# A change to a kernel

A Trainium2 kernel in raw Bass for eight cores. Each change is traced through the code before it is run; then its result is given, and at the end why.

## The inputs

From the reference program:

~~~python
kernel_name = 'mk_decoder_postln_d2_seqx_r8_44b737'
~~~

The reference program's inputs, by name, type and shape, before any split over the cores:

~~~text
x: float32 [32, 64, 256]
ctx_1024: float32 [32, 64, 128]
mask_BxS2_bf1: bool [32, 64]
L0_attn_Wq: float32 [256, 256]
L0_attn_Wk: float32 [16, 256]
L0_attn_Wv: float32 [16, 256]
L0_attn_Wo: float32 [256, 256]
L0_xattn_Wq: float32 [256, 2048]
L0_xattn_Wk: float32 [128, 2048]
L0_xattn_Wv: float32 [128, 2048]
L0_xattn_Wo: float32 [2048, 256]
L0_xattn_gq: float32 [128]
L0_xattn_gk: float32 [128]
L0_ffn_w_gate: int8 [256, 1024]
L0_ffn_w_up: int8 [256, 1024]
L0_ffn_w_down: int8 [1024, 256]
L0_ffn_s_gate: float32 [1024]
L0_ffn_s_up: float32 [1024]
L0_ffn_s_down: float32 [256]
L1_attn_Wq_c: float32 [256, 64]
L1_attn_Wq_up: float32 [64, 2048]
L1_attn_Wk: float32 [256, 128]
L1_attn_Wv: float32 [256, 128]
L1_attn_W_comp: float32 [4096, 128]
L1_attn_q_norm_w: float32 [128]
L1_attn_k_norm_w: float32 [128]
L1_attn_sink: float32 [16]
L1_attn_Wg: float32 [4, 512, 256]
L1_attn_Wo: float32 [1024, 256]
L1_xattn_Wq: float32 [256, 2048]
L1_xattn_Wk: float32 [128, 1024]
L1_xattn_Wv: float32 [128, 1024]
L1_xattn_Wo: float32 [2048, 256]
L1_ffn_wq_gate: int32 [704, 256]
L1_ffn_s_gate: float32 [704]
L1_ffn_wq_up: int32 [704, 256]
L1_ffn_s_up: float32 [704]
L1_ffn_wq_down: int32 [256, 704]
L1_ffn_s_down: float32 [256]
~~~

## The kernel

This version passes the check below. Parts that the changes do not touch are left out, as marked.

~~~python
from contextlib import ExitStack
import concourse.bass as bass
from concourse import mybir
F32 = mybir.dt.float32
BF16 = mybir.dt.bfloat16
F32R = mybir.dt.float32r
I32 = mybir.dt.int32
I8 = mybir.dt.int8
U8 = mybir.dt.uint8
ALU = mybir.AluOpType
ACT = mybir.ActivationFunctionType
AX = mybir.AxisListType
NCORES = 8
P = 128
B, T, D = 32, 64, 256
CB = B // NCORES
CN = CB * T
NT = CN // P
KD = D // P
H, HD = 16, 128
NP = H // 2
NU = H // 4
KV = 8
# ... lines 24 to 26 left out
LN_EPS = 1e-5
FF0 = 1024 // P
FF1_SIZES = [128] * 5 + [64]
FF1N = 704
FF1P = 6 * P
KEY_BANK = {("kt0", 2): 4, ("kt0", 3): 5, ("kt0", 6): 4, ("kt0", 7): 5}
def step_order():
    both = (0, 1)
    early = [("k0", i) for i in range(8)] + [("va0", i) for i in range(8)] + [("kt0", 0), ("kt0", 1)]
    turned1, valued1 = (lambda g: [("vt1", g)]), (lambda g: [("v1", p, j) for p in (2 * g, 2 * g + 1) for j in both])
    late = [("kt0", i) for i in range(2, 6)] + [("q0", 0), ("kt0", 6), ("q0", 1), ("kt0", 7)] + [("q0", i) for i in range(2, NP)]
# ... lines 38 to 53 stand in the diff
        at[name] = (n, b, uses[b])
    return steps, at
STEPS, STEP_AT = step_order()
BY_TILE = (0, 3, 4, 5)
NORMS = [sum(NT if n in BY_TILE else 1 for n in range(L)) for L in range(6)]
LAST_Q1 = max((n for n in STEPS if STEP_AT[n][1] == 0), key=STEPS.index)
LAST_V1 = {b: max((n for n in STEPS if n[0] == "v1" and STEP_AT[n][1] == b), key=STEPS.index) for b in (0, 1, 7)}
class Order:
    def __init__(self, eng, sem):
        self.eng, self.sem, self.n = eng, sem, 0
    def count(self, ins):
        ins.then_inc(self.sem, 1)
        self.n += 1
        return self.n
    def then(self, ins):
        self.eng.wait_ge(self.sem, self.count(ins))
def build(nc, a, out):
    ctx = ExitStack()
    step_no = {name: n for name, (n, _, _) in STEP_AT.items()}
    with ctx:
        def sb(name, shape, dt=F32):
            return ctx.enter_context(nc.sbuf_tensor(name, shape, dt))
        def sem(name):
            return ctx.enter_context(nc.semaphore(name))
# ... lines 78 to 81 left out
        def view(region, at, *shape):
# ... lines 83 to 85 left out
            v = region[:, at:at + n]
# ... lines 87 to 100 left out
        early = sb("early", [P, 456])
        late = sb("late", [P, 828])
# ... lines 103 to 106 left out
        OT = sb("OT", [P, 2048])
# ... lines 108 to 132 left out
        ps = ctx.enter_context(nc.psum_tensor("ps", [P, 8, 512], F32))
        XT, a0k_w, a0v_w = view(first, 0, KD, CN), view(first, 512, KD, P), view(first, 768, KD, 16)
        ident, causal, headmask, ctxT = view(early, 0, P), view(early, P, T), view(early, 192, 8), view(early, 200, CN)
        keep, blockmask, cols = view(late, 0, T), view(late, 64, NB), view(late, 68, 40)
        cos1, sin1, turn1 = view(late, 108, T), view(late, 172, T)[0:64], view(late, 236, T)
        sd0, sd1, sinkB = view(late, 300, D), view(late, 556, D), view(late, 812, H)
# ... lines 139 to 145 left out
        x1v_w, x1o_w, x1k_w, up_w = view(S1, 0, KV, HD), view(S1, 1024, H, D), view(S1, 5120, KV, HD), view(S1, 6144, NU, 4, P)
# ... lines 147 to 151 left out
        kraw, qT = view(S5, 0, NT, H, HD), view(S5, 0, H, CN)
# ... lines 153 to 163 left out
        rotA, rotB = view(S7, 1808, 2, 2 * CN), view(S7, 2832, 2, 2 * CN)
# ... lines 165 to 170 left out
        SQ1 = OT[:].rearrange("p (s i a m) -> p s i a m", s=2, i=2, a=2)
# ... lines 172 to 181 left out
        x_hi, x_lo = (r[:, 0:KD * CN].rearrange("p (k n) -> p k n", k=KD) for r in (HI, LO))
        f1_raw = [f1_f32[:, 1408 * j:1408 * (j + 1)].rearrange("p (k n) -> p k n", n=FF1N) for j in range(2)]
        f1_parts = ((f1d, f1_f32[:, 2816:4096].rearrange("p (j n) -> p j n", n=D), slice(0, P), (slice(0, 5), slice(None))),
                    (f1d, f1_tail[0:64], slice(0, 64), (5, slice(None))),
                    (f1g, f1_raw[0], slice(0, P), (slice(None), slice(0, FF1N))),
                    (f1u, f1_raw[1], slice(0, P), (slice(None), slice(0, FF1N))))
        h_hi, h_lo = (r[:, KD * CN:2 * KD * CN].rearrange("p (k n) -> p k n", k=2) for r in (HI, LO))
        (d_x, d_first, d_early, d_a0, d_a0o, d_xv, d_xq, d_const, d_f0, d_l1, d_l1o, d_up, d_comp, d_x1, d_kw, d_x1q, d_f1, d_ck, d_out) = (
            sem("d_" + n) for n in ("x", "first", "early", "a0", "a0o", "xv", "xq", "const", "f0", "l1", "l1o", "up", "comp", "x1", "kw",
                                    "x1q", "f1", "ck", "out"))
        d_xk, d_xo = [sem(f"d_xk{i}") for i in range(3)], [sem(f"d_xo{i}") for i in range(2)]
# ... lines 193 to 199 stand in the diff
        y_done, y_read, ln_var, ln_log, ln_std, ln_done = (sem(n) for n in ("y_done", "y_read", "ln_var", "ln_log", "ln_std", "ln_done"))
        a0_w, a0_qmm, a0_kmm, a0_vmm, a0_q, a0_k, a0_vbd, a0_kbd = (
# ... lines 202 to 208 stand in the diff
        f_xhi, f_xlo, f_mm, f_silu, f_hid, f_hhi, f_hlo, f_down = (
            [sem(f"f{i}_{n}") for i in range(2)] for n in ("xhi", "xlo", "mm", "silu", "hid", "hhi", "hlo", "down"))
        (l_qcmm, l_qc, l_kmm, l_kcp, l_ckmm, l_cksum, l_ksq, l_ksum, l_kln, l_krs, l_keys, l_ckss, l_ckln, l_ckrs, l_ckv, l_ckT) = (
            sem("l_" + n) for n in ("qcmm", "qc", "kmm", "kcp", "ckmm", "cksum", "ksq", "ksum", "kln", "krs", "keys", "ckss", "ckln",
                                    "ckrs", "ckv", "ckT"))
        class Unit:
            s_done = s_free = z_ready = tanh = exp = cz = cexp = p_ready = t_done = pt_ready = v_done = ot_a = ot_v = o_done = None
        def unit(n, *more):
            U = Unit()
            U.s_done, U.s_free, U.exp, U.p_ready, U.t_done, U.pt_ready, U.o_done = (
                sem(f"{n}_{w}") for w in ("s_done", "s_free", "exp", "p_ready", "t_done", "pt_ready", "o_done"))
            return U, [sem(f"{n}_{w}") for w in more]
# ... lines 221 to 223 left out
        U4, _ = unit("xa1")
# ... lines 225 to 228 left out
        def bank(i, n=512):
            return ps[:, i, 0:n]
        def step_bank(*step):
            return STEP_AT[step][1]
        def wait_copied(eng, *step):
            _, b, use = STEP_AT[step]
            eng.wait_ge(step_free[b], use)
# ... lines 236 to 241 left out
        def _(sp):
# ... lines 243 to 245 left out
            load(early[:], a["early"], d_early)
# ... lines 247 to 255 left out
            load(late[:], a["late"], d_const)
# ... lines 257 to 261 left out
            sp.wait_ge(step_mm, step_no["va0", 7] + 1)
# ... lines 263 to 266 left out
            sp.wait_ge(step_mm, step_no["q0", NP - 1] + 1)
# ... lines 268 to 275 left out
            sp.wait_ge(step_mm, step_no["v1", NP - 1, 1] + 1)
# ... lines 277 to 286 left out
        def _(g):
# ... lines 288 to 293 left out
            for i, rows in ((0, slice(0, 64)), (1, slice(64, P))):
                g.memset(picks[rows, i, 3:4], 1.0).then_inc(const_g, 1)
                g.memset(picks[rows, 1 - i, 19:20], 1.0).then_inc(const_g, 1)
# ... lines 297 to 308 left out
                g.tensor_tensor(ksq[:, i, :], raw, raw, ALU.mult).then_inc(k_sq, 1)
            g.wait_ge(d_f0, 16)
            def first_weights(cuts):
                for c in cuts:
                    cut = slice(768 * c, 768 * c + 768)
                    g.tensor_copy(W0[:, cut], raw0.bitcast(I8)[:, cut]).then_inc(f0_cvt, 1)
            first_weights(range(3))
            g.wait_ge(k_rs, 1)
            for i in range(8):
                t, q = i % 2, i // 2
                raw = kraw[:, t, 4 * q:4 * q + 4, :]
# ... lines 320 to 325 stand in the diff
                g.tensor_tensor(x1q_lo[:, :, cut], x1q_w[:, :, cut], x1q_hi[:, :, cut].bitcast(F32), ALU.subtract).then_inc(q1_wlo, 1)
            g.wait_ge(f1_int, 5)
            for n in range(2):
                w, src, p, at = f1_parts[n]
                scale = sd1.unsqueeze(1).broadcast_to([P, 5, D]) if n == 0 else sd1[0:64]
                g.tensor_tensor(src, src, scale, ALU.mult).then_inc(f1_scaled, 1)
            for n, (w, src, p, at) in enumerate(f1_parts):
                g.wait_ge(f1_hi, n + 1)
                lo, hi = w[1][(p,) + at], w[0][(p,) + at].bitcast(F32)
                if n >= 2:
                    for k in range(KD):
# ... lines 337 to 345 left out
        def _(pe):
            mm = pe.matmul
            issued = []
            def step(*name):
# ... lines 350 to 352 left out
                _, b, use = STEP_AT[name]
                if use >= 2:
                    pe.wait_ge(step_free[b], use - 1)
# ... lines 356 to 364 left out
            def cross_keys0(i):
# ... lines 366 to 371 left out
                mm(bank(b), ctxT[:, t * P:(t + 1) * P], xk_w[:, q * 512:(q + 1) * 512], start=True, stop=True).then_inc(step_mm, 1)
            def cross_keysT0(i):
# ... lines 374 to 378 left out
                last.then_inc(step_mm, 1)
            def values_turned(vt, slot, kv_w):
# ... lines 381 to 383 left out
                last.then_inc(step_mm, 1)
            def values_out(vo, p, half, o_w, slot, shared):
                b = step(vo, p, half)
                wait_copied(pe, "vt" + vo[1], slot)
                for j in range(2):
                    for l in range(2):
                        s = 2 * half + j
                        x = VT[:, slot % 2, (p % 2 if shared else l) * CN + s * T:(p % 2 if shared else l) * CN + (s + 1) * T]
                        last = mm(ps[64 * l:64 * l + 64, b, j * D:(j + 1) * D], x, o_w[:, 2 * p + l, :], start=True, stop=True,
                                  skip_group_check=True)
                last.then_inc(step_mm, 1)
            def values0(i):
                at = step("va0", i)
# ... lines 397 to 400 left out
                for l in range(2):
                    last = mm(ps[:, at, l * D:(l + 1) * D], xv_w[:, 2 * i + l, :], xo_w[:, 2 * i + l, :], start=True, stop=True,
                              skip_group_check=True)
                last.then_inc(step_mm, 1)
            def turned1(gr):
                if gr == 0:
                    pe.wait_ge(d_x1, 16)
                values_turned("vt1", gr, x1v_w)
            def values1_pair(p):
                for half in range(2):
                    values_out("v1", p, half, x1o_w, p // 2, True)
            def keys1(i):
# ... lines 413 to 415 left out
                last.then_inc(step_mm, 1)
            def queries(name, i, w, between=None):
# ... lines 418 to 421 left out
                    h = 2 * i + l
                    for k in range(KD):
                        last = mm(ps[:, b, l * CN:(l + 1) * CN], w[:, k, h * HD:(h + 1) * HD], XT[:, k, :], start=k == 0, stop=k == 1,
                                  skip_group_check=True)
                last.then_inc(step_mm, 1)
            def square_sums(u):
                first, last_, b = ((0, 1, scale_bank(0)), (2, 3, scale_bank(1)))[u // 2]
                pe.wait_ge(q_sq, 2 * u + 2)
                for g in range(4):
                    last = mm(ps[32 * g:32 * g + 32, b, 0:CN], pick[:, 32 - u:64 - u], SQ[:, u % 2, g, :], start=u == first, stop=u == last_,
                              skip_group_check=True)
# ... lines 433 to 439 stand in the diff
                for i in range(2):
                    for a in range(2):
                        g = 2 * i + a
                        last = mm(ps[32 * g:32 * g + 32, scale_bank(2), 0:CN], picks[:, i, 3 - u:35 - u], SQ1[:, u % 2, i, a, :],
                                  start=u == 0, stop=u == NU - 1, skip_group_check=True)
                last.then_inc(q_sum, 1)
            def query_scales(n):
                pe.wait_ge(r_row, n + 1)
                for t in range(NT):
                    last = pe.transpose(ps[:, scale_bank(n), t * P:(t + 1) * P], rrows[n][:, t * P:(t + 1) * P], ident)
                last.then_inc(r_T, 1)
            def score(U, u, b, w, keys, masked=False):
                if masked:
                    mm(bank(b), identb[:], vmaskb[:].rearrange("p q t l k -> p (q t l k)"), start=True, stop=False, skip_group_check=True)
                for q in range(2):
                    for t in range(NT):
                        for l in range(2):
                            h = 4 * u + 2 * q + l
                            for j in range(2):
# ... lines 459 to 463 left out
                                last = mm(o, qT[:, h, s * T:(s + 1) * T], keys(h, s), start=not masked, stop=True, skip_group_check=True)
# ... lines 465 to 473 left out
            def weigh0(u):
                pe.wait_ge(U1.pt_ready, u + 1)
                at = [step("w0", u, l) for l in range(2)]
                if u == 0:
                    pe.wait_ge(d_ctxk, 16)
                for t in range(NT):
                    for j in range(2):
                        for l in range(2):
                            rows = slice(64 * l, 64 * l + 64)
                            o = ps[:, at[l], :].rearrange("p (q t j m) -> p q t j m", q=2, t=NT, j=2)[:, :, t, j, :]
                            last = mm(o, ctxk[rows, 2 * t + j, :], PTx[rows, u % 2, :, t, j * T:(j + 1) * T], start=True, stop=True,
                                      skip_group_check=True)
                            if (t, j) == (1, 1):
                                last.then_inc(step_mm, 1)
# ... lines 488 to 528 left out
            def score0(u):
# ... lines 530 to 537 left out
                mm(bank(4 + u % 2), identb[:], causalb[:].rearrange("p h k -> p (h k)"), start=True, stop=False, skip_group_check=True)
# ... lines 539 to 619 left out
            for i in range(NP):
                queries("q0", i, xq_w, (lambda: query_scales(0)) if i == 5 else None)
# ... lines 622 to 636 left out
            query_scales(1)
# ... lines 638 to 652 left out
            values_out("v1", 1, 0, x1o_w, 0, True)
            wait_copied(pe, "vt1", 1)
            transposes(2)
            values_out("v1", 1, 1, x1o_w, 0, True)
# ... lines 657 to 696 left out
            values_out("v1", 3, 0, x1o_w, 1, True)
            transposes(3)
            values_out("v1", 3, 1, x1o_w, 1, True)
            pe.wait_ge(xt_ready, 2)
            pe.wait_ge(d_l1, 16)
            for k in range(KD):
                for j in range(2):
                    last = mm(ps[64 * j:64 * j + 64, 2, 0:CN], cq_w[:, k, :], XT[:, k, :], start=k == 0, stop=k == 1, skip_group_check=True)
            last.then_inc(l_qcmm, 1)
            for k in range(KD):
                last = mm(ps[:, 3, 0:CN], k1_w[:, k, :], XT[:, k, :], start=k == 0, stop=k == 1)
# ... lines 708 to 714 stand in the diff
                if u == 1:
                    wait_copied(pe, "qr", NU - 1)
                    wait_copied(pe, "qp", NU - 1)
                if u >= 2:
                    pe.wait_ge(U3.s_free, u)
                score(U3, u, score_bank3(u), W1, lambda h, s: (keysT, keysS)[h // 2 % 2][:, s, :])
            def compressed():
                pe.wait_ge(d_comp, 16)
                for n in range(4 * KD):
                    m4, k = divmod(n, KD)
# ... lines 725 to 729 left out
            def values3():
                at = step("va", 0)
                for b, k in ((0, 0), (1, 0), (0, 1), (1, 1), (2, 0), (3, 0), (2, 1), (3, 1)):
                    last = mm(ps[64 * (b % 2):64 * (b % 2) + 64, at, b // 2 * P:(b // 2 + 1) * P], XT[:, k, b * T:(b + 1) * T],
                              v1_w[:, k, :], start=k == 0, stop=k == 1, skip_group_check=True)
                last.then_inc(step_mm, 1)
            def rope_pair(u):
                qr, qp = step("qr", u), step("qp", u)
                if u == 1:
                    pe.wait_ge(l_cksum, 1)
                for a in range(2):
                    first = mm(ps[:, qr, a * CN:(a + 1) * CN], up_w[0:64, u, a, :], qcT[0:64, :], start=True, stop=True, skip_group_check=True)
                    second = mm(ps[:, qp, a * CN:(a + 1) * CN], up_w[64:P, u, a, :], qcT[64:P, :], start=True, stop=True, skip_group_check=True)
                first.then_inc(step_mm, 1)
                second.then_inc(step_mm, 1)
            def plain(u):
                qn = step("qn", u)
                if u == 1:
                    pe.wait_ge(l_kcp, 1)
                for a in range(2):
                    last = mm(ps[:, qn, a * CN:(a + 1) * CN], up_w[0:64, u, 2 + a, :], qcT[0:64, :], start=True, stop=True, skip_group_check=True)
                last.then_inc(step_mm, 1)
            compressed()
            pe.wait_ge(l_qc, 1)
            pe.wait_ge(d_up, 16)
            rope_pair(0)
            plain(0)
            pe.wait_ge(l_ksq, 1)
            mm(ps[:, 2, 0:CN], ones[:], l1k, start=True, stop=True).then_inc(l_ksum, 1)
            rope_pair(1)
            plain(1)
# ... lines 761 to 766 stand in the diff
            turned_sums(1)
# ... lines 768 to 774 stand in the diff
            score3(1)
            values3()
            def group_product(u):
                pe.wait_ge(U3.ot_v, u + 1)
                pe.wait_ge(U3.ot_a, u + 1)
                if u == 0:
                    pe.wait_ge(d_l1o, 16)
                    pe.wait_ge(r_rq, 3)
                    wait_copied(pe, *LAST_V1[7])
                else:
                    pe.wait_ge(g_cp, u)
                for half in range(KD):
                    for h in range(4):
                        last = mm(ps[:, 7, half * CN:(half + 1) * CN], wg_w[:, 4 * u + h, half * P:(half + 1) * P], OTu[:, u % 2, :, h, :],
                                  start=h == 0, stop=h == 3, skip_group_check=True)
                last.then_inc(g_mm, 1)
            def project(u):
# ... lines 792 to 797 stand in the diff
                            last = mm((Yp[:, 0, :], Y3p)[t], VT[:, u % 2, half * CN + t * P:half * CN + (t + 1) * P],
                                      wo_w[:, KD * u + half, :], start=t == 1 and half == 0, stop=half == KD - 1, skip_group_check=True)
                        last.then_inc((y3_done, y_done)[t], 1)
                    return
                for half in range(KD):
                    for t in range(NT):
                        last = mm(Yp[:, t, :], VT[:, u % 2, half * CN + t * P:half * CN + (t + 1) * P], wo_w[:, KD * u + half, :],
                                  start=u == 0 and half == 0 and t == 0, stop=u == NU - 2 and half == KD - 1 and t == 1, skip_group_check=True)
                last.then_inc(U3.o_done, 1)
            values_out("v1", 4, 1, x1o_w, 2, True)
            values_out("v1", 5, 0, x1o_w, 2, True)
            turned1(3)
            values_out("v1", 5, 1, x1o_w, 2, True)
            for u in range(NU):
# ... lines 812 to 823 left out
                if u == 0:
                    pe.wait_ge(d_ck, 16 * CB)
                    wait_copied(pe, "va", 0)
                    wait_copied(pe, *LAST_V1[0])
                    wait_copied(pe, *LAST_V1[1])
                for t in range(NT):
                    for j in range(2):
                        o = bank(t).rearrange("p (q l m) -> p q l m", q=2, l=2)[:, :, :, j * T:(j + 1) * T]
# ... lines 832 to 853 left out
            for i in range(NP):
# ... lines 855 to 867 left out
                last.then_inc(step_mm, 1)
# ... lines 869 to 895 left out
        def _(act):
            act_ = act.activation
            def step_copy(dst, step):
                n, b, _ = STEP_AT[step]
                act.wait_ge(step_mm, n + 1)
                act_(dst, bank(b), ACT.Copy).then_inc(step_free[b], 1)
            def xt_copy(n):
                act.wait_ge(xt_psum, n)
                act_(XT.rearrange("p k n -> p (k n)"), bank(7), ACT.Copy).then_inc(xt_ready, 1)
# ... lines 905 to 910 left out
                act.wait_ge(ln_var, NORMS[L] + n + 1)
                act_(std[:, t:t + 1], mv[:, t, 1:2], ACT.Ln, bias=eps5).then_inc(ln_log, 1)
                act.wait_ge(ln_log, NORMS[L] + n + 1)
                act_(rstd[:, t:t + 1], std[:, t:t + 1], ACT.Exp, scale=-0.5).then_inc(ln_std, 1)
            def values_copy(vo, p, half):
                step_copy(VO[:, p, 2 * half:2 * half + 2, :].rearrange("p b n -> p (b n)"), (vo, p, half))
            def q_scales(n, scale, bias):
                act.wait_ge(q_sum, (NU // 2, NU)[n])
                act_(rrows[n], ps[:, scale_bank(n), 0:CN], ACT.Ln, scale=scale, bias=bias).then_inc(r_ln, 1)
                act.wait_ge(r_ln, n + 1)
                act_(rrows[n], rrows[n], ACT.Exp, scale=-0.5).then_inc(r_row, 1)
            def turned_scales():
                act.wait_ge(q_sum, 2 * NU)
                act_(rrows[2], ps[:, scale_bank(2), 0:CN], ACT.Copy).then_inc(r_row, 1)
                act.wait_ge(r_rq, 3)
                act_(rq[:], rq[:], ACT.Ln, bias=eps6b).then_inc(r_ln, 1)
                act.wait_ge(r_ln, 3)
                act_(rq[:], rq[:], ACT.Exp, scale=-0.5).then_inc(r_scale, 1)
            act.preload_act_table_set("natural_log_exp_and_others")
            def exp0(u):
                act.wait_ge(U0.s_free, u + 1)
                act_(e0[:, u % 2, :], e0[:, u % 2, :], ACT.Exp, scale=0.25).then_inc(U0.exp, 1)
            def raw_keys(i):
                t, q = i % 2, i // 2
                step_copy(kraw[:, t, 4 * q:4 * q + 4, :].rearrange("p h n -> p (h n)"), ("k0", i))
            raw_keys(1)
            raw_keys(3)
            act.wait_ge(a0_qmm, 1)
            act_(q0T.rearrange("p a n -> p (a n)"), bank(5), ACT.Copy).then_inc(a0_q, 1)
# ... lines 940 to 945 left out
            def turned0(u):
# ... lines 947 to 949 left out
                act_(PT0, bank(3), ACT.Copy).then_inc(U0.pt_ready, 1)
# ... lines 951 to 971 left out
            def turned_keys(i):
                n, b, _ = STEP_AT["kt0", i]
                act.wait_ge(step_mm, n + 1)
                act_(kT0[:, 2 * i:2 * i + 2, :].rearrange("p h n -> p (h n)"), bank(b), ACT.Copy, scale=gqk_c).then_inc(step_free[b], 1)
# ... lines 976 to 982 left out
            def squares(i):
                u, half = divmod(i, 2)
                wait_copied(act, "q0", i)
                if u >= 2:
                    act.wait_ge(q_sum, u - 1)
                act_(SQ[:, u % 2, 2 * half:2 * half + 2, :], qT[:, 2 * i:2 * i + 2, :], ACT.Square).then_inc(q_sq, 1)
# ... lines 989 to 991 left out
            def turned_pairs(U, u):
                act.wait_ge(U.t_done, u + 1)
                if u >= 2 and U is U1:
                    act.wait_ge(step_mm, step_no["w0", u - 2, 1] + 1)
                elif u >= 2:
                    act.wait_ge(U.o_done, u - 1)
                act_(PTx[:, u % 2].rearrange("p q t m -> p (q t m)"), bank(2 + u % 2), ACT.Copy).then_inc(U.pt_ready, 1)
            def turned1(gr):
                step_copy(VT[:, gr % 2, :], ("vt1", gr))
# ... lines 1001 to 1006 left out
            last_n, last_b, _ = STEP_AT["q0", NP - 1]
            act.wait_ge(step_mm, last_n + 1)
            act.wait_ge(q_sum, NU - 2)
            act_(SQ[:, 1, 2:4, :].rearrange("p h n -> p (h n)"), bank(last_b), ACT.Square).then_inc(q_sq, 1)
            step_copy(qT[:, H - 2:H, :].rearrange("p h n -> p (h n)"), ("q0", NP - 1))
# ... lines 1012 to 1030 left out
            values_copy("v1", 0, 0)
            ln_rstd(1)
            values_copy("v1", 0, 1)
            def ffn(i, sg, xt_no, L):
# ... lines 1035 to 1041 left out
                act_(x_hi.rearrange("p k n -> p (k n)"), bank(7), ACT.Copy).then_inc(f_xhi[i], 1)
                if i == 0:
                    values_copy("v1", 1, 1)
# ... lines 1045 to 1060 left out
            values_copy("v1", 2, 0)
            ln_rstd(2)
            values_copy("v1", 2, 1)
            xt_copy(3)
            values_copy("v1", 3, 1)
            act.wait_ge(l_qcmm, 1)
            act_(qcT, ps[:, 2, 0:CN], ACT.Copy).then_inc(l_qc, 1)
            def plain_copy(u):
                n, b, _ = STEP_AT["qn", u]
                act.wait_ge(step_mm, n + 1)
                for q, rows in ((0, slice(64, P)), (1, slice(0, 64))):
                    h = 4 * u + 2 * q
                    act_(qT[rows, h:h + 2, :].rearrange("p h n -> p (h n)"), ps[rows, b, :], ACT.Copy).then_inc(plain_done, 1)
                if u >= 2:
                    act.wait_ge(q_sum, NU + u - 1)
                act_(SQ1[:, u % 2, 1].rearrange("p a m -> p (a m)"), bank(b), ACT.Square).then_inc(step_free[b], 1)
            def turned_squares(u):
                _, b, _ = STEP_AT["qr", u]
                act.wait_ge(rot_read, u + 1)
                act_(SQ1[:, u % 2, 0].rearrange("p a m -> p (a m)"), bank(b), ACT.Square).then_inc(step_free[b], 1)
            act.wait_ge(l_kcp, 1)
            act_(l1k, ps[:, 3, 0:CN], ACT.Square).then_inc(l_ksq, 1)
            plain_copy(0)
            turned_squares(0)
            act.wait_ge(l_cksum, 1)
            act_(ckv, ckt, ACT.Square, accum_out=cks[:, 0:1]).then_inc(l_ckss, 1)
            act.wait_ge(l_ckss, 1)
            act_(cks[:, 1:2], cks[:, 0:1], ACT.Ln, scale=1.0 / HD, bias=eps6[0:16]).then_inc(l_ckln, 1)
            act.wait_ge(l_ckln, 1)
            act_(cks[:, 2:3], cks[:, 1:2], ACT.Exp, scale=-0.5).then_inc(l_ckrs, 1)
            act.wait_ge(const_v, 2)
            act_(sinkexp8[:], sinkexp8[:], ACT.Exp).then_inc(const_a, 1)
            act.wait_ge(l_ksum, 1)
# ... lines 1094 to 1102 stand in the diff
            def exp3(u, beside=None):
                act.wait_ge(U3.s_free, u + 1)
                sw = E[:, u % 2, :, 0:T]
                act_(sw, sw, ACT.Tanh, scale=1.0 / 50.0).then_inc(U3.tanh, 1)
                act.wait_ge(U3.tanh, u + 1)
                for q in range(2):
                    for l in range(2):
                        h = 4 * u + 2 * q + l
                        x = E[:, u % 2, 4 * q:4 * q + 4, 0:T].rearrange("p (t l) k -> p l t k", l=2)[:, l]
                        act_(x, x, ACT.Exp, scale=50.0, bias=sinkneg[:, h:h + 1]).then_inc(U3.exp, 1)
                if beside:
                    beside()
                act.wait_ge(U3.cz, u + 1)
                act_(cb[:, u % 2], cb[:, u % 2], ACT.Exp).then_inc(U3.cexp, 1)
            def first_values():
                values_copy("v1", 5, 0)
                turned1(3)
            exp3(0)
            values_copy("v1", 4, 1)
            exp3(1, first_values)
            for u in range(NU):
# ... lines 1124 to 1127 left out
                if u == 0:
                    values_copy("v1", 6, 0)
                    values_copy("v1", 7, 0)
                    values_copy("v1", 7, 1)
# ... lines 1132 to 1134 left out
                act_(OTu[:, u % 2, 1].rearrange("p h m -> p (h m)"), bank(1), ACT.Copy).then_inc(U3.ot_a, 1)
                if u + 2 < NU:
                    exp3(u + 2)
                if u == 0:
                    act.wait_ge(d_x1q, 16)
                    act.wait_ge(rope_done, NP)
                    act.wait_ge(d_ck, 16 * CB)
                cut = slice(512 * u, 512 * u + 512)
# ... lines 1143 to 1157 left out
            act_(x_hi.rearrange("p k n -> p (k n)"), bank(7), ACT.Copy).then_inc(q1_xhi, 1)
            turned_keys1(3)
            def ffn1_high(n):
# ... lines 1161 to 1163 left out
                w, src, p, at = f1_parts[n]
                act_(w[0][(p,) + at], src, ACT.Copy).then_inc(f1_hi, 1)
            for i in range(NP):
                step_copy(qT[:, 2 * i:2 * i + 2, :].rearrange("p h n -> p (h n)"), ("q1", i))
# ... lines 1168 to 1185 left out
        def _(v):
            order = Order(v, v_own)
            tt, ts_, red = v.tensor_tensor, v.tensor_scalar, v.tensor_reduce
            def layer_norm(L, scale_row=None):
                v.wait_ge(y_done, L + 1)
                if scale_row is None:
                    tt(Y[:], Yp, X[:], ALU.add).then_inc(y_read, 1)
# ... lines 1193 to 1195 left out
                if scale_row is not None:
                    order.then(tt(Y[:], Y[:], X[:], ALU.add))
# ... lines 1198 to 1214 left out
            def last_tile_apart(L, done, apart):
                v.wait_ge(done, 1)
                order.then(tt(Y[:, 0, :], Yp[:, 0, :], X[:, 0, :], ALU.add))
                partly = order.count(tt(Y[:, 1, :], Yp[:, 1, :], X[:, 1, :], ALU.add))
# ... lines 1219 to 1221 left out
                tt(Y[:, 1, :], apart, Y[:, 1, :], ALU.add).then_inc(y_read, 1)
# ... lines 1223 to 1241 left out
            def step_wait(step):
                v.wait_ge(step_mm, step_no[step] + 1)
                return step_bank(*step)
            def values_copy(vo, p, half):
                b = step_wait((vo, p, half))
                v.tensor_copy(VO[:, p, 2 * half:2 * half + 2, :].rearrange("p b n -> p (b n)"), bank(b)).then_inc(step_free[b], 1)
# ... lines 1248 to 1255 left out
            v.tensor_copy(k0T, bank(2, CN)).then_inc(a0_k, 1)
            v.wait_ge(a0_vmm, 1)
            v.wait_ge(const_g, 2)
            for j in range(2):
                cp = v.tensor_copy(v0bd[64 * j:64 * j + 64, :, 16 * j:16 * j + 16],
                                   ps[64 * j:64 * j + 64, 3, 0:CB * 32].rearrange("p (b n) -> p b n", n=32)[:, :, 16 * j:16 * j + 16])
                if j == 0:
                    order.then(cp)
            cp.then_inc(a0_vbd, 1)
            def raw_keys(i):
                t, q = i % 2, i // 2
                b = step_wait(("k0", i))
                v.tensor_copy(kraw[:, t, 4 * q:4 * q + 4, :].rearrange("p h n -> p (h n)"), bank(b)).then_inc(step_free[b], 1)
            def key_sums(i):
                t, q = i % 2, i // 2
                v.wait_ge(k_sq, i + 1)
                red(kss[:, t, 4 * q:4 * q + 4], ksq[:, i, :].rearrange("p (h n) -> p h n", n=HD), AX.X, ALU.add).then_inc(k_red, 1)
            def front0(u):
                e = e0[:, u % 2, :].rearrange("p (h k) -> p h k", k=T)
                s = bank(4 + u % 2).rearrange("p (h k) -> p h k", k=T)
# ... lines 1276 to 1282 left out
            def masks():
                order.then(ts_(vmaskb[:, 0, :, 0, :], vmask8[:], -1.0, 1e30, ALU.add, ALU.mult))
# ... lines 1285 to 1287 left out
            def sinks():
                order.then(ts_(sinkneg[:], sinkB, 0.0, -1.0, ALU.max, ALU.mult))
                order.then(tt(sinkexp[:], sinkB, sinkneg[:], ALU.add))
                for t in range(NT):
                    pick_t = lambda x: x[:].rearrange("p u (q t l) -> p (u q) t l", q=2, t=NT)[:, :, t, :]
                    order.then(v.tensor_copy(pick_t(sink8), sinkB.rearrange("p (q l) -> p q l", l=2)))
                    cp = v.tensor_copy(pick_t(sinkexp8), sinkexp[:].rearrange("p (q l) -> p q l", l=2))
                    if t < NT - 1:
                        order.then(cp)
                cp.then_inc(const_v, 1)
            def divide0(u):
                e = e0[:, u % 2, :].rearrange("p (h k) -> p h k", k=T)
                v.wait_ge(U0.exp, u + 1)
                order.then(red(sm[:], e, AX.X, ALU.add))
# ... lines 1302 to 1308 left out
            tt(a0q_w[:, 0:KD, :], a0q_w[:, 0:KD, :], a0q_w[:, KD:2 * KD, :], ALU.add).then_inc(a0_w, 1)
# ... lines 1310 to 1318 left out
            def weighed0(u):
# ... lines 1320 to 1322 left out
                v.tensor_copy(OT0[:, u % 2, :], bank(2, P)).then_inc(U0.ot_v, 1)
# ... lines 1324 to 1336 left out
            tt(Y[:, 0, :], Yp[:, 0, :], X[:, 0, :], ALU.add).then_inc(y0_read, 1)
# ... lines 1338 to 1342 left out
            def turned_keys(i):
                b = step_wait(("kt0", i))
                v.tensor_scalar(kT0[:, 2 * i:2 * i + 2, :].rearrange("p h n -> p (h n)"), bank(b), gqk_c, None,
                                ALU.mult).then_inc(step_free[b], 1)
            v.wait_ge(y_done, 1)
            tt(Y[:, 1, :], Yp[:, 1, :], X[:, 1, :], ALU.add).then_inc(y_read, 1)
# ... lines 1349 to 1353 left out
            def softmax_max(U, u, beside=None):
                e, s = E64[:, u % 2], bank(4 + u % 2).rearrange("p (g k) -> p g k", k=T)
# ... lines 1356 to 1367 left out
            def softmax_divide(U, u, masked=False):
                e = E64[:, u % 2]
                v.wait_ge(U.exp, u + 1)
                order.then(red(sm[:], e, AX.X, ALU.add))
# ... lines 1372 to 1376 left out
            def query_scales(n):
                units = (slice(0, NU // 2), slice(NU // 2, NU))[n]
                v.wait_ge(r_T, n + 1)
                for t in range(NT):
                    cp = v.tensor_copy(rq[:].rearrange("p u (q t l) -> p u q t l", q=2, t=NT)[:, units, :, t, :],
                                       ps[:, scale_bank(n), t * P:(t + 1) * P].rearrange("p (q l r) -> p r q l", q=2, l=2)[:, units])
                    if t == 0:
                        order.then(cp)
                cp.then_inc(r_rq, 1)
                v.wait_ge(r_rq, n + 1)
            def turned_sums():
                v.wait_ge(r_T, 3)
                for t in range(NT):
                    parts = ps[:, scale_bank(2), t * P:(t + 1) * P].rearrange("p (i l q r) -> p r q l i", i=2, l=2, q=2)[:, 0:NU]
                    added = red(rq[:].rearrange("p u (q t l) -> p u q t l", q=2, t=NT)[:, :, :, t, :], parts, AX.X, ALU.add)
                    if t == 0:
                        order.then(added)
                added.then_inc(r_rq, 1)
                v.wait_ge(r_scale, 1)
            for i in range(NP - 1):
                b = step_wait(("q0", i))
                v.tensor_copy(qT[:, 2 * i:2 * i + 2, :].rearrange("p h n -> p (h n)"), bank(b)).then_inc(step_free[b], 1)
# ... lines 1399 to 1406 left out
                if i == 4:
                    query_scales(0)
# ... lines 1409 to 1414 left out
            softmax_max(U1, 3, beside=lambda: query_scales(1)).then_inc(U1.s_free, 1)
# ... lines 1416 to 1420 left out
            values_copy("v1", 1, 0)
            def ffn(i, su, xt_no):
# ... lines 1423 to 1425 left out
                tt(x_lo.rearrange("p k n -> p (k n)"), bank(7), x_hi.rearrange("p k n -> p (k n)").bitcast(F32),
# ... lines 1427 to 1440 left out
            values_copy("v1", 3, 0)
# ... lines 1442 to 1445 left out
            r3 = lambda x: x.rearrange("p (b t) -> p b t", t=T)
            v.wait_ge(l_kmm, 1)
            tt(r3(l1t1[0:64, :]), r3(ps[0:64, 3, 0:CN]), cosb, ALU.mult)
            tt(r3(l1t2[0:32, :]), r3(ps[32:64, 3, 0:CN]), sinb[32:64], ALU.mult)
            order.then(tt(r3(l1t2[32:64, :]), r3(ps[0:32, 3, 0:CN]), sinb[0:32], ALU.mult))
            v.tensor_copy(l1t1[64:P, :], ps[64:P, 3, 0:CN]).then_inc(l_kcp, 1)
            order.then(tt(l1t1[0:64, :], l1t1[0:64, :], l1t2[0:64, :], ALU.add))
            def rotate(u):
                b = step_wait(("qr", u))
                straight = tt(r3(rotA[:, u % 2, :]), r3(bank(b)), cosq, ALU.mult)
                straight.then_inc(rot_read, 1)
# ... lines 1457 to 1462 stand in the diff
                    h = 4 * u + 2 * q
                    tt(qT[rows, h:h + 2, :].rearrange("p h n -> p (h n)"), rotA[rows, u % 2, :], rotB[rows, u % 2, :],
                       ALU.add).then_inc(rope_done, 1)
            v.wait_ge(l_ckmm, 1)
            order.then(v.tensor_copy(ckt, ps[0:16, 5, 0:HD]))
            for g in range(1, 4):
                add = tt(ckt, ckt, ps[32 * g:32 * g + 16, 5, 0:HD], ALU.add)
                if g < 3:
                    order.then(add)
            add.then_inc(l_cksum, 1)
            rotate(0)
            rotate(1)
            v.wait_ge(l_ckrs, 1)
            v.wait_ge(d_kw, 16)
            v.scalar_tensor_tensor(out=ckv, in0=ckt, scalar=cks[:, 2:3], in1=kwB, op0=ALU.mult, op1=ALU.mult).then_inc(l_ckv, 1)
            v.wait_ge(l_krs, 1)
            v.wait_ge(l_kcp, 1)
            v.scalar_tensor_tensor(out=keysT[:, :, 0:T], in0=r3(l1t1), scalar=qkw_c, in1=r3(l1k), op0=ALU.mult,
                                   op1=ALU.mult).then_inc(l_keys, 1)
            v.wait_ge(l_ckT, 1)
            ts_(keysT[:, :, T:W1], ps[:, 2, CN:CN + 16].rearrange("p (b n) -> p b n", n=NB), qw_c, None, ALU.mult).then_inc(l_keys, 1)
            v.wait_ge(l_keys, 2)
            for lower, upper in ((slice(0, 64), slice(64, P)), (slice(64, P), slice(0, 64))):
# ... lines 1486 to 1491 stand in the diff
                v.wait_ge(U3.v_done, u + 1)
                if u >= 2:
                    v.wait_ge(U3.o_done, u - 1)
                v.tensor_copy(OTu[:, u % 2, 0].rearrange("p h m -> p (h m)"), bank(0)).then_inc(U3.ot_v, 1)
            def front3(u):
                e = E[:, u % 2]
                v.wait_ge(U3.s_done, u + 1)
                if u >= 2:
                    v.wait_ge(U3.t_done, u - 1)
                tt(e.rearrange("p (q g) k -> p q g k", q=2), ps[:, score_bank3(u):score_bank3(u) + 2, 0:4 * W1].rearrange("p q (g k) -> p q g k", k=W1),
                   rq[:, u, :].rearrange("p (q g) -> p q g", q=2).unsqueeze(3).broadcast_to([P, 2, 4, W1]), ALU.mult).then_inc(U3.s_free, 1)
            def compressed3(u):
# ... lines 1504 to 1506 left out
                order.then(tt(c[:, :, 0:NB], e[:, :, T:W1], blockmask.unsqueeze(1).broadcast_to([P, 8, NB]), ALU.add))
# ... lines 1508 to 1510 left out
            def back3(u):
# ... lines 1512 to 1514 left out
                summed = order.count(red(sm[:], sw, AX.X, ALU.add))
                v.wait_ge(U3.cexp, u + 1)
                csummed = order.count(red(csum[:], c, AX.X, ALU.add))
                v.wait_ge(v_own, summed)
                added = order.count(tt(sm[:], sm[:], sinkexp8[:, u, :], ALU.add))
# ... lines 1520 to 1527 left out
            def group_copy(u):
# ... lines 1529 to 1531 left out
                v.tensor_copy(VT[:, u % 2, :], bank(7)).then_inc(g_cp, 1)
# ... lines 1533 to 1535 left out
            b = step_wait(("va", 0))
            for j in range(2):
                cp = v.tensor_copy(vals[0:T].rearrange("p (i j) n -> p j i n", j=2)[:, j],
                                   ps[64 * j:64 * j + 64, b, 0:CN].rearrange("p (i n) -> p i n", n=HD))
            cp.then_inc(step_free[b], 1)
            back3(0)
            compressed3(1)
            values_copy("v1", 5, 1)
            values_copy("v1", 6, 1)
# ... lines 1545 to 1554 left out
            def second_keys():
                b = step_wait(("k1", 1))
                v.tensor_copy(kT1[:, 2:4, :].rearrange("p h n -> p (h n)"), bank(b)).then_inc(step_free[b], 1)
# ... lines 1558 to 1560 left out
            tt(x_lo.rearrange("p k n -> p (k n)"), bank(7), x_hi.rearrange("p k n -> p (k n)").bitcast(F32), ALU.subtract).then_inc(q1_xlo, 1)
# ... lines 1562 to 1596 left out
def layouts(i):
# ... lines 1598 to 1602 left out
    qT, kT = g["L0_attn_Wq"].T, g["L0_attn_Wk"].T
# ... lines 1604 to 1625 left out
    a0_q = np.concatenate([qT[:, (heads + straight).ravel()], qT[:, (heads + partner).ravel()]], 0)
    shared = {
# ... lines 1628 to 1630 left out
        "late": side(c["keep"], c["blockmask"], columns(g["L0_xattn_gq"]), columns(g["L0_xattn_gk"]), gap,
# ... lines 1632 to 1651 left out
    own = [{"first": side(folded(xT[i]), a0_kv), "early": side(c["ident"], c["causal"], c["headmask"], ctxT[i]), "x": x[i],
# ... lines 1653 to 1666 left out
~~~

## The check

Each version is built for the chip and then run in the instruction-level simulator with its race detector on. The run must end, and the outputs must be finite and agree with the reference within bounds. A version can fail by a data race, a semaphore race, a deadlock, NaN or inf, wrong values, a read of memory that it has not written, or a refusal by the build. The simulator fills memory that was never written with NaN and refuses most reads of bytes that still belong to an earlier tile.

## Change 1, to the kernel above

~~~diff
--- before.py
+++ after.py
@@ -38,16 +38,17 @@
     weighed = lambda u: [("w0", u, l) for l in both]
     late += weighed(0) + turned1(0) + weighed(1) + turned1(1) + weighed(2) + weighed(3) + valued1(0) + turned1(2) + valued1(1)
     rope = [(name, u) for u in range(NU) for name in ("qr", "qp", "qn")]
-    behind = [("v1", 4, 0), ("va", 0), ("v1", 4, 1), ("v1", 5, 0), ("vt1", 3), ("v1", 5, 1)] + valued1(3)
+    behind = [("va", 0), ("v1", 4, 1), ("v1", 5, 0), ("vt1", 3), ("v1", 5, 1)] + valued1(3)
     rest = [("k1", i) for i in range(4)] + [("q1", i) for i in range(NP)]
-    steps, uses, at = early + late + rope + behind + rest, {}, {}
+    steps, uses, at = early + late + rope[:9] + [("v1", 4, 0)] + rope[9:] + behind + rest, {}, {}
     fixed = dict(KEY_BANK)
     fixed.update((("w0", u, l), l) for u in range(NU) for l in both)
     fixed.update((("q0", i), i % 2) for i in range(NP))
     fixed["vt1", 0] = fixed["vt1", 1] = 7
     fixed["k1", 3] = 4
     fixed.update(zip(rope, (0, 1, 7, 4, 5, 3, 0, 1, 7, 4, 5, 0)))
-    fixed.update(zip(behind, (1, 0, 7, 1, 0, 7, 1, 0, 1, 7)))
+    fixed["v1", 4, 0] = 6
+    fixed.update(zip(behind, (0, 7, 1, 0, 7, 1, 0, 1, 7)))
     for n, name in enumerate(steps):
         b = fixed[name] if name in fixed else (0, 1, 7)[n % 3] if n < len(early) else n % 2
         uses[b] = uses.get(b, 0) + 1
@@ -193,7 +194,7 @@
         v_own, a_own, g_own = sem("v_own"), sem("a_own"), sem("g_own")
         d_ctxk, gains = sem("d_ctxk"), sem("gains")
         const_v, const_g, const_a = sem("const_v"), sem("const_g"), sem("const_a")
-        step_mm, step_free = sem("step_mm"), {b: sem(f"step_free{b}") for b in (0, 1, 3, 4, 5, 7)}
+        step_mm, step_free = sem("step_mm"), {b: sem(f"step_free{b}") for b in (0, 1, 3, 4, 5, 6, 7)}
         y0_read, f1_scaled = sem("y0_read"), sem("f1_scaled")
         y3_done, y4_done = sem("y3_done"), sem("y4_done")
         xt_psum, xt_ready = sem("xt_psum"), sem("xt_ready")
@@ -202,7 +203,7 @@
             sem("a0_" + n) for n in ("w", "qmm", "kmm", "vmm", "q", "k", "vbd", "kbd"))
         k_sq, k_red, k_ln, k_rs, k_norm = (sem("k_" + n) for n in ("sq", "red", "ln", "rs", "norm"))
         q_sq, q_sum, r_ln, r_row, r_T, r_rq, r_scale = (sem(n) for n in ("q_sq", "q_sum", "r_ln", "r_row", "r_T", "r_rq", "r_scale"))
-        rope_done, plain_done, rot_read = sem("rope_done"), sem("plain_done"), sem("rot_read")
+        rope_done, plain_done, rot_read, plain_sq = sem("rope_done"), sem("plain_done"), sem("rot_read"), sem("plain_sq")
         f0_cvt, f1_cvt, f1_hi, f1_int = (sem(n) for n in ("f0_cvt", "f1_cvt", "f1_hi", "f1_int"))
         q1_whi, q1_wlo, q1_xhi, q1_xlo = (sem("q1_" + n) for n in ("whi", "wlo", "xhi", "xlo"))
         g_mm, g_cp = sem("g_mm"), sem("g_cp")
@@ -320,6 +321,13 @@
                 g.tensor_tensor(raw, raw, krs0[:, t, 4 * q:4 * q + 4].unsqueeze(2).broadcast_to([P, 4, HD]),
                                 ALU.mult).then_inc(k_norm, 1)
             first_weights(range(3, N_F0))
+            for u in (2, 3):
+                g.wait_ge(rot_read, u + 1)
+                wait_copied(g, "qp", u)
+                for q, rows in ((0, slice(0, 64)), (1, slice(64, P))):
+                    h = 4 * u + 2 * q
+                    g.tensor_tensor(qT[rows, h:h + 2, :].rearrange("p h n -> p (h n)"), rotA[rows, u % 2, :], rotB[rows, u % 2, :],
+                                    ALU.add).then_inc(rope_done, 1)
             for c in range(NU):
                 cut = slice(512 * c, 512 * c + 512)
                 g.wait_ge(q1_whi, c + 1)
@@ -433,7 +441,10 @@
                 last.then_inc(q_sum, 1)
             def turned_sums(u):
                 wait_copied(pe, "qr", u)
-                wait_copied(pe, "qn", u)
+                if u < NU - 1:
+                    wait_copied(pe, "qn", u)
+                else:
+                    pe.wait_ge(plain_sq, 1)
                 if u == 0:
                     pe.wait_ge(const_g, 7)
                     pe.wait_ge(y_read, 4)
@@ -708,7 +719,10 @@
             last.then_inc(l_kmm, 1)
             def score3(u):
                 pe.wait_ge(rope_done, 2 * u + 2)
-                pe.wait_ge(plain_done, 2 * u + 2)
+                if u < NU - 1:
+                    pe.wait_ge(plain_done, 2 * u + 2)
+                else:
+                    wait_copied(pe, "qn", u)
                 if u == 0:
                     pe.wait_ge(l_keys, 4)
                     wait_copied(pe, "qn", 1)
@@ -761,6 +775,7 @@
             turned_sums(0)
             rope_pair(2)
             plain(2)
+            values_out("v1", 4, 0, x1o_w, 2, True)
             pe.wait_ge(l_ckv, 1)
             pe.wait_ge(l_kln, 1)
             pe.transpose(ps[:, 2, CN:CN + 16], ckv, ident[0:16, 0:16]).then_inc(l_ckT, 1)
@@ -768,7 +783,6 @@
             rope_pair(3)
             plain(3)
             turned_sums(2)
-            values_out("v1", 4, 0, x1o_w, 2, True)
             turned_sums(NU - 1)
             score3(0)
             query_scales(2)
@@ -792,6 +806,7 @@
                 pe.wait_ge(g_cp, u + 1)
                 if u == 0:
                     pe.wait_ge(y_read, 4)
+                    wait_copied(pe, "v1", 4, 0)
                 if u == NU - 1:
                     for t in range(NT):
                         for half in range(KD):
@@ -1094,9 +1109,14 @@
             act_(l1k, ps[:, 2, 0:CN], ACT.Ln, scale=1.0 / HD, bias=eps6).then_inc(l_kln, 1)
             act.wait_ge(l_kln, 1)
             act_(l1k, l1k, ACT.Exp, scale=-0.5).then_inc(l_krs, 1)
-            for u in range(1, NU):
+            for u in range(1, NU - 1):
                 plain_copy(u)
                 turned_squares(u)
+            u, (n, b, _) = NU - 1, STEP_AT["qn", NU - 1]
+            act.wait_ge(q_sum, NU + u - 1)
+            turned_squares(u)
+            act.wait_ge(step_mm, n + 1)
+            act_(SQ1[:, u % 2, 1].rearrange("p a m -> p (a m)"), bank(b), ACT.Square).then_inc(plain_sq, 1)
             values_copy("v1", 4, 0)
             turned_scales()
             act.preload_act_table_set("exp_and_others")
@@ -1457,6 +1477,8 @@
                 b = step_wait(("qp", u))
                 crossed = tt(r3(rotB[:, u % 2, :]), r3(bank(b)), turnq, ALU.mult)
                 crossed.then_inc(step_free[b], 1)
+                if u >= 2:
+                    return
                 v.wait_ge(rot_read, u + 1)
                 wait_copied(v, "qp", u)
                 for q, rows in ((0, slice(0, 64)), (1, slice(64, P))):
@@ -1486,6 +1508,11 @@
                 v.tensor_copy(keysS[lower], keysT[upper]).then_inc(l_keys, 1)
             rotate(2)
             rotate(3)
+            b = STEP_AT["qn", 3][1]
+            v.wait_ge(plain_sq, 1)
+            for q, rows in ((0, slice(64, P)), (1, slice(0, 64))):
+                cp = v.tensor_copy(qT[rows, 12 + 2 * q:14 + 2 * q, :].rearrange("p h n -> p (h n)"), ps[rows, b, :])
+            cp.then_inc(step_free[b], 1)
             turned_sums()
             v.wait_ge(const_a, 1)
             def out_copy3(u):
~~~

### Trace

1. The hunks, in order.
- `step_order`: ("v1", 4, 0) moves from `behind` to just after `rope[:9]`; its bank goes from 1 to 6. The `behind` banks lose their first entry.
- `step_free` gains a key 6; a new semaphore `plain_sq` appears.
- GpSimd: for u = 2, 3 it adds `rotA` and `rotB` into `qT` and increments `rope_done`.
- PE `turned_sums(3)` waits on `plain_sq`; `score3(3)` waits for the ("qn", 3) copy in place of `plain_done`.
- PE: `values_out("v1", 4, 0, ...)` now follows `plain(2)`; `project(0)` also waits for its copy.
- ACT: u = 3 does `turned_squares`, then squares bank b into `SQ1`, with no `qT` copy.
- DVE: `rotate` returns early for u >= 2; a copy of qn3 into `qT` follows `rotate(3)`.

2. Step numbering. PE issues qr0, qp0, qn0, qr1, qp1, qn1, qr2, qp2, qn2, then v1(4,0), then qr3, qp3, qn3. The list is `rope[:9] + [("v1", 4, 0)] + rope[9:]`. These agree, so the `step_mm` thresholds fit. The nine remaining `behind` steps get nine banks: va 0, v1(4,1) 7, v1(5,0) 1, vt1(3) 0, v1(5,1) 7, then 1, 0, 1, 7. Each keeps its earlier bank.

3. Does GpSimd read only finished rotations? It waits `rot_read` >= 3 and the ("qp", 2) copy, then `rot_read` >= 4 and ("qp", 3). `straight` increments `rot_read` after writing `rotA`, and `crossed` increments `step_free[b]` after writing `rotB`. Both operands are SBUF and `qT` is SBUF, so no PSUM access by GpSimd arises. Slots 0 and 1 are distinct for u = 2, 3, and no printed later rotation overwrites them. This closes.

4. `rope_done` now has two incrementing engines. DVE gives 4 for u = 0, 1. GpSimd starts only after `rot_read` reaches 3, incremented by `rotate(2)`, which DVE issues after `rotate(1)` and its adds; the Trainium skill calls the DVE queue strict FIFO. So values 5 to 8 come from GpSimd, and `score3(2)` waits 6, `score3(3)` waits 8. The count is consistent in the printed lines.

5. The qn3 bank. The `rope` tuple ends in 0, so qn3 is bank 0. ACT squares it and increments `plain_sq` to 1; DVE waits `plain_sq` >= 1, copies two row halves to `qT` heads 12 to 15, and the second copy increments `step_free[0]` once. The two reads are ordered across engines. PE's next bank 0 step, va, waits for that count. `SQ1` slot 1 is rewritten only after `q_sum` >= 4 + 2 = 6, that is after `turned_sums(1)`. This closes.

6. Bank 6: what else lives there while v1(4,0) is outstanding? `step` gives it use 1, so no `step_free` wait precedes its write. `turned_sums(0)` on the same PE queue has already waited `y_read` >= 4, the same wait that `project(0)` makes before writing `Yp`. The earlier reader of `Yp` is thus finished. The question left is `scale_bank(2)`, whose definition is left out.

7. `scale_bank(2)` can be fixed from the printed lines of the passing code. `turned_sums(u)` accumulates into `ps[32*g.., scale_bank(2), 0:CN]` with `start=u == 0`, `stop=u == NU - 1`, on all 128 partitions and columns 0 to 255, so its bank must stay untouched from u = 0 to u = 3.
- Banks 0, 1 and 7 take qr2, qp2 and qn2 between `turned_sums(0)` and `turned_sums(1)`; each fills 512 columns.
- Banks 4 and 5 take qr3 and qp3 before `turned_sums(2)`.
- Bank 3 takes qn1 just before `turned_sums(0)`, which waits only for qr0 and qn0.
- Bank 2 holds `l_ksum` in `ps[:, 2, 0:CN]`, read by the `Ln` that increments `l_kln`; PE waits `l_kln` only after `turned_sums(0)`.

Every bank but 6 is excluded, and the `y_read` >= 4 wait inside `turned_sums(0)` fits `Yp` lying there. The diff does not alter `scale_bank`.

8. The new PE order on bank 6 is then: `turned_sums(0)`, v1(4,0), `turned_sums(1)`, `turned_sums(2)`, `turned_sums(3)`. v1(4,0) writes `ps[64*l:64*l+64, 6, j*D:(j+1)*D]` for j = 0, 1, so all 512 columns of both halves, with `start=True`. The u = 0 sums in columns 0 to 255 are destroyed. The Trainium skill says that a first matmul clears the written bits of the whole bank on its quadrants and a later one without the flag adds where the bit is set. So `turned_sums(1)` to `(3)` add their sums onto value data in columns 0 to 255.

9. When does ACT read v1(4,0)? Its order is `plain_copy(1)`, `turned_squares(1)`, the u = 2 pair, the wait `q_sum` >= 6, `turned_squares(3)`, the square with `plain_sq`, then `values_copy("v1", 4, 0)`. `turned_sums(0)` and `(1)` are covered by `q_sum` 4 + 2 = 6. `turned_sums(2)` needs only `wait_copied` of qr2 and qn2, earlier ACT work, and would raise `q_sum` to 7; the copy waits only for `step_mm`. `turned_sums(3)` waits for the qr3 copy and for `plain_sq` = 1, both from instructions just before the copy.

10. So with `plain_sq` at 1, PE may write bank 6 columns 0:CN in `turned_sums(3)` while ACT reads all 512 columns of bank 6 in `values_copy`. No `wait_copied(pe, "v1", 4, 0)` occurs before `project(0)`, far later. Neither is ordered with the other, and `turned_sums(2)` is equally unordered with that read. The Trainium skill says TensorE writing and ScalarE reading one bank and quadrant together collide.

11. Remaining places. `project(0)` waits for the bank 6 copy, and `group_product(0)` still waits `r_rq` >= 3, so `Yp` itself is guarded. `U3` scores of unit 3 wait for the bank 0 copy by DVE after its `qT` writes; this closes. No circular wait shows: ACT's `q_sum` >= 6 depends on `turned_sums(1)`, whose inputs come from earlier ACT steps.

12. Forecast. The bank 6 reuse lands inside the open accumulation of the query sums. Values would be spoiled on every schedule, but the unordered PE write against ACT read of bank 6 is met during the run by the race detector, before any comparison of outputs. A data race is expected, with wrong values as the alternative.

Verdict before the run: it fails with a data race (chance of passing: 4 in 100).

### Result

The version failed with a data race.

~~~text
PsumBankConflict: PSUM bank conflict (core 0): Activation READ(ps) and the earlier PE WRITE(ps) both use PSUM bank 6, partitions 0-31, and nothing orders them: the earlier instruction is PE instruction #561 and engine Activation is only synchronized with PE instructions through #560.
Prior Instruction I-957 :  PE Matmult wait:S[step_free7]>=10 out=[dt.float32@ps_set+3072:[[4096, 32], [1, 256]]] in=[dt.float32@OT_set:[[2048, 128], [1, 256]], dt.float32@picks_set+1:[[72, 128], [1, 32]]] start_tensor_calc=False stop_tensor_calc=False tile_size=(128, 32) tile_position=(0, 0) 
Current Instruction I-1912 : ACT Activation wait:S[step_mm]>=61 out=[dt.float32@S3_set+4096:[[8192, 128], [1, 512]]] in=[dt.float32@ps_set+3072:[[4096, 128], [1, 512]], 0, 1, 0] func=ActivationFunctionType.Copy  update:S[step_free6]++1
~~~

## Trying a fix

Steps 8 to 10 found it. `ps_set+3072` is bank 6; `picks_set+1` is 3 - u with u = 2, so #561 belongs to `turned_sums(2)`; I-1912, waiting for `step_mm` 61, copies v1(4,0). The values need another bank: bank 3, between qn1 and `score3(0)`.

~~~diff
--- before.py
+++ after.py
@@ -48,5 +48,5 @@
     fixed["k1", 3] = 4
     fixed.update(zip(rope, (0, 1, 7, 4, 5, 3, 0, 1, 7, 4, 5, 0)))
-    fixed["v1", 4, 0] = 6
+    fixed["v1", 4, 0] = 3
     fixed.update(zip(behind, (0, 7, 1, 0, 7, 1, 0, 1, 7)))
     for n, name in enumerate(steps):
@@ -195,5 +195,5 @@
         d_ctxk, gains = sem("d_ctxk"), sem("gains")
         const_v, const_g, const_a = sem("const_v"), sem("const_g"), sem("const_a")
-        step_mm, step_free = sem("step_mm"), {b: sem(f"step_free{b}") for b in (0, 1, 3, 4, 5, 6, 7)}
+        step_mm, step_free = sem("step_mm"), {b: sem(f"step_free{b}") for b in (0, 1, 3, 4, 5, 7)}
         y0_read, f1_scaled = sem("y0_read"), sem("f1_scaled")
         y3_done, y4_done = sem("y3_done"), sem("y4_done")
@@ -726,5 +726,5 @@
                 if u == 0:
                     pe.wait_ge(l_keys, 4)
-                    wait_copied(pe, "qn", 1)
+                    wait_copied(pe, "v1", 4, 0)
                 if u == 1:
                     wait_copied(pe, "qr", NU - 1)
@@ -807,5 +807,4 @@
                 if u == 0:
                     pe.wait_ge(y_read, 4)
-                    wait_copied(pe, "v1", 4, 0)
                 if u == NU - 1:
                     for t in range(NT):
~~~

Bank 6 keeps its open sums. In bank 3, v1(4,0) is use 2 and waits for the qn1 copy; `score3(0)` waits for count 2 before it likely writes banks 2 and 3. That copy needs only PE work issued before `score3(0)`, so no cycle shows. The remaining risk is a fault the first one hid: left-out reuse of `rotA` or `rotB` while GpSimd reads them, or a left-out wait for `plain_done` 8. Chance of passing: 77 in 100.

The patched version passed the check.

The run confirms that bank 3 holds v1(4,0) without a conflict; the patched version was not run on a chip. The patch cures the fault, and v1(4,0) keeps its earlier place in PE order. It gives up bank 6 for the step, and `score3(0)` can no longer start before ACT's copy of it. That `score3(0)` writes bank 3 was a guess at the left-out `score_bank3`. No printed place shows the same slip.

## Why change 1 failed

The rule that decides is on the Trainium skill's PSUM page: two engines on one bank and quadrant need an order, and one first matmul clears the written bits of the whole bank on its quadrants. Before the change v1(4,0) stood in bank 1, guarded by `step_free[1]`, so bank 6 held only the sums between u = 0 and u = 3.

A chip run (not run) would be harmed. A PE write and a ScalarE read of one bank and quadrant at the same time are a collision on that page, and v1(4,0) destroys the u = 0 sums on every schedule.

The trace in hindsight. The forecast was right. Steps 9 and 10 decided it, and the message's pair is the one with `turned_sums(2)`.

Step 8, "add their sums onto value data", is false. The j = 1 matmuls with `start=True` clear the whole bank's bits on their quadrants and set only columns 256 to 511, so `turned_sums(1)` overwrites columns 0 to 255. The u = 0 sums are lost, and ACT would read sums there, not values.

Step 7, "which waits only for qr0 and qn0", is false: `turned_sums(0)` also waits `const_g` >= 7 and `y_read` >= 4. Neither wait covers the qn1 copy, so bank 3 stays excluded.

Step 7 inferred the unprinted `scale_bank(2)`; the message confirms bank 6. The patched version does not lose the sums, since v1(4,0) leaves bank 6.

To carry over. When a step moves to another PSUM bank, find every accumulation open in that bank and quadrant across the new PE position. A first matmul there spoils the open sums, and a wait for the step's reader does not bring them back, so a step that makes one needs another bank or quadrant, or a PE position outside the open accumulation. Separately, check that each later PE write to the new place waits for the step's reader.
